# A change to a kernel

A Trainium2 kernel in raw Bass. Each change is traced through the code before it is run; then its result is given, and at the end why.

## The inputs

From the reference program:

~~~python
kernel_name = 'mk_cond_seq_d2_seqx_r8_4e9589'
~~~

The reference program's inputs, by name, type and shape:

~~~text
x: float32 [16, 128, 144]
cond_1152: float32 [16, 144]
L0_cond_w_adaln: float32 [144, 864]
L0_cond_b_adaln: float32 [864]
L0_cond_w_qkv: float32 [144, 432]
L0_cond_b_qkv: float32 [432]
L0_cond_w_proj: float32 [144, 144]
L0_cond_b_proj: float32 [144]
L0_cond_w_gate: float32 [144, 4]
L0_cond_w1: float32 [4, 144, 576]
L0_cond_b1: float32 [4, 576]
L0_cond_w2: float32 [4, 576, 144]
L0_cond_b2: float32 [4, 144]
L1_cond_ln1_w: float32 [144]
L1_cond_ln1_b: float32 [144]
L1_cond_wq: float32 [144, 144]
L1_cond_wk: float32 [144, 144]
L1_cond_wv: float32 [144, 144]
L1_cond_wo: float32 [144, 144]
L1_cond_wo_b: float32 [144]
L1_cond_ln2_w: float32 [144]
L1_cond_ln2_b: float32 [144]
L1_cond_fc1_w: float32 [144, 576]
L1_cond_fc1_b: float32 [576]
L1_cond_fc2_w: float32 [576, 144]
L1_cond_fc2_b: float32 [144]
L1_cond_ada_w: float32 [144, 864]
L1_cond_ada_b: float32 [864]
~~~

## The kernel

This version passes the check below. Parts that the changes do not touch are left out, as marked.

~~~python
from contextlib import ExitStack
import concourse.bass as bass
from concourse import mybir
ALU = mybir.AluOpType
ACT = mybir.ActivationFunctionType
AX = mybir.AxisListType
F32 = mybir.dt.float32
F32R = mybir.dt.float32r
BF16 = mybir.dt.bfloat16
P = 128
BATCH, SEQ, C = 16, 128, 144
HEADS, HD = 16, 9
EXPERTS, HID = 4, 576
SCALE = HD ** -0.5
EPS = (1e-6, 1e-5)
CM = P
CR = C - CM
SLOT = 32
NS = P // SLOT
G = 4
NG = BATCH // G
# ... lines 22 to 28 stand in the diff
MROWS = SROWS + 2
CT = HD * HEADS
ROWS8 = 8 * HEADS
VW = 32
MT0 = EXPERTS * HID // P
MT1 = 5
MSET = (0, 1, 3, 4)
def build(nc, x, cond, w_adaln, b_adaln, w_qkv, b_qkv, w_proj, b_proj, w_gate, w1, b1, w2, b2,
          ln1_w, ln1_b, wq, wk, wv, wo, wo_b, ln2_w, ln2_b, fc1_w, fc1_b, fc2_w, fc2_b,
          ada_w, ada_b, out):
    qk_dram = nc.dram_tensor("qk_scratch", [G, 2, PARTS, CT, SEQ], BF16).ap()
    gate_dram = nc.dram_tensor("gate_scratch", [2, 2, BATCH, C], F32).ap()
    with ExitStack() as ctx:
        def sb(name, shape, dt=F32):
            return ctx.enter_context(nc.sbuf_tensor(name, shape, dt))
# ... lines 44 to 51 stand in the diff
        stats = sb("stats", [P, G, 6])
        msum, mdif, sq2, mean, vdif, vown = [sb(n, [P, G]) for n in
# ... lines 54 to 57 left out
        xn = sb("xn", [P, G, CM])
        xr = sb("xr", [P, G, NS, SLOT])
# ... lines 60 to 69 left out
        lnm = sb("lnm", [P, 4])
        lnr = sb("lnr", [P, 4])
        c_nat = sb("c_nat", [BATCH, C + 1])
        c_tmp = sb("c_tmp", [BATCH, 3 * C])
        cT = sb("cT", [P, BATCH])
        cTr = sb("cTr", [CR + 1, BATCH])
        gates = sb("gates", [BATCH, 2, 2 * C])
# ... lines 77 to 83 left out
        wqk_hi = [sb(f"wqk_hi{l}", [P, 2 * C], F32R) for l in range(2)]
        wqk_lo = [sb(f"wqk_lo{l}", [P, 2 * C], F32R) for l in range(2)]
        wqk_r = [sb(f"wqk_r{l}", [P, 2 * C], F32R) for l in range(2)]
        wv_r = [sb(f"wv_r{l}", [P, C], F32R) for l in range(2)]
        wo_m = [sb(f"wo_m{l}", [P, C]) for l in range(2)]
        wo_r = [sb(f"wo_r{l}", [CR + 1, C]) for l in range(2)]
# ... lines 90 to 101 left out
        w2_sb = sb("w2_sb", [P, EXPERTS * MT1, C])
# ... lines 103 to 105 left out
        hid4 = sb("hid4", [P, GT])
        NA = 6 * C
        ada_m = [hid[:, (2 * l) * NA:(2 * l + 1) * NA] for l in range(2)]
        ada_r = [hid[0:CR + 1, (2 * l + 1) * NA:(2 * l + 2) * NA] for l in range(2)]
        o = 4 * NA
        s1 = hid[:, o:o + N0]
        s1r = hid[:, o + N0:o + 2 * N0]
        o += 2 * N0
        sf = hid[:, o:o + N1]
        sfr = hid[:, o + N1:o + 2 * N1]
        parts = sb("parts", [P, 3, PARTS, GT], BF16)
        resid = sb("resid", [P, GT])
        QA = sb("QA", [P, G, HEADS, SEQ], BF16)
        KA = sb("KA", [P, G, HEADS, SEQ], BF16)
        V = sb("V", [P, G, HEADS, VW])
# ... lines 121 to 156 left out
        def need(eng, name, value):
            if isinstance(value, int) and value <= 0:
                return
            eng.wait_ge(s[name], value)
        def xt(t):
            return xs[:, bass.ds(t * C, C)] if not isinstance(t, int) else xs[:, t * C:(t + 1) * C]
        def col(tile, ph, t):
            return tile[:, ph, t:t + 1] if isinstance(t, int) else tile[:, ph, bass.ds(t, 1)]
        def following(ph, g):
# ... lines 166 to 172 stand in the diff
                own = k < G
                if pos + LEAD < QUADS * G or (own and not last):
                    yield "MAX", pos + LEAD
                if own:
                    yield "SCORE", pos
                if not last and pos in (3, 4, 5):
                    yield "QK_PARTS", pos - 3
                if not last and pos in (5, 8, 12):
                    yield "LOAD", (1, (5, 8, 12).index(pos))
                if pos - 1 < QUADS * G and not (first and pos == 0):
                    yield "PV", pos - 1
                if q == 2 and (k + 1 < G or (own and not last)):
# ... lines 185 to 192 stand in the diff
                if pos == 0:
                    yield "V3", 0
# ... lines 195 to 214 stand in the diff
                    yield "QK", t
                    yield "QK_PARTS", t
                for j in range(G):
                    yield "LOAD", (0, j)
# ... lines 219 to 235 stand in the diff
                    yield "LOGITS", 0
                if not (first and m < 4):
                    yield "UP", m
                if L == 0 and m == 6:
                    yield "LOGITS_T", 0
                if L == 0 and m == 10:
                    yield "MIX", 0
# ... lines 243 to 257 left out
        def phases(eng, setup, attention, mlp):
            def group(order, stage, L, g):
                for what, i in order:
                    if what == "MLP":
                        mlp(*i, L, 0)
                    elif what == "START":
                        attention(*i, L + 1, 0, True)
                    else:
                        stage(what, i, L, g)
            setup()
# ... lines 268 to 274 stand in the diff
                group(mlp_order(L, True, False), mlp, L, 0)
                with eng.Fori(1, NG - 1) as g:
                    group(mlp_order(L, False, False), mlp, L, g)
                group(mlp_order(L, False, True), mlp, L, NG - 1)
        def after(ph, g):
            return (ph + 1, 0) if isinstance(g, int) and g == NG - 1 else (ph, g + 1)
        def inputs_used(eng, ph, g):
            if isinstance(g, int) and g == 0:
                ph, g = ph - 1, NG
# ... lines 284 to 287 left out
        def rows(t):
            return P if t < 2 else 2 * HEADS
# ... lines 290 to 296 left out
        def _(sp):
# ... lines 298 to 301 left out
            def load_ada(L, w, b):
                done = s[f"ld_ada{L}"]
                sp.dma_start(ada_m[L], w[0:CM, :]).then_inc(done, 16)
                sp.dma_start(ada_r[L][0:CR, :], w[CM:C, :]).then_inc(done, 16)
                sp.dma_start(ada_r[L][CR:CR + 1, :], b.unsqueeze(0)).then_inc(done, 16)
            load_ada(0, w_adaln, b_adaln)
            sp.dma_start(sq[0][:, :], w_qkv[0:CM, :]).then_inc(s["ld_qkv0"], 16)
            need(sp, "zeroed", 1)
            for k in range(NS):
# ... lines 311 to 329 stand in the diff
                        sp.dma_start(sqr[1][SLOT * k:SLOT * k + CR, i * C:(i + 1) * C],
                                     w[CM:C, :]).then_inc(s["ld_qkv1"], 16)
                e = w1.rearrange("e c h -> c e h")
# ... lines 333 to 340 stand in the diff
                    sp.dma_start(s1r[a:a + CR, :].rearrange("p (e h) -> p e h", e=EXPERTS),
                                 e[CM:C]).then_inc(s["ld_w1"], 16)
                    sp.dma_start(s1r[a + CR:a + CR + 1, :], b1f).then_inc(s["ld_w1"], 16)
                    sp.dma_start(sgr[a:a + CR, :], w_gate[CM:C, :]).then_inc(s["ld_w1"], 16)
                    sp.dma_start(sfr[a:a + CR, :], fc1_w[CM:C, :]).then_inc(s["ld_f1"], 16)
                    sp.dma_start(sfr[a + CR:a + CR + 1, :], fc1_b.unsqueeze(0)).then_inc(s["ld_f1"], 16)
                half = P // 2
                for e in range(EXPERTS):
                    m, odd = MT1 * e, e % 2
                    sp.dma_start(w2_sb[:, m + odd:m + odd + 4, :],
                                 w2[e, odd * half:odd * half + 4 * P, :].rearrange("(m p) c -> p m c", p=P)
                                 ).then_inc(s["ld_w2"], 16)
                    if odd:
                        sp.dma_start(w2_sb[half:P, m, :], w2[e, 0:half, :]).then_inc(s["ld_w2"], 16)
                    else:
                        sp.dma_start(w2_sb[0:half, m + 4, :], w2[e, 4 * P:HID, :]).then_inc(s["ld_w2"], 16)
                sp.dma_start(b2_sb[:, :, :], b2.partition_broadcast(P)).then_inc(s["ld_w2"], 16)
                sp.dma_start(f2_sb[:, 0:4, :],
                             fc2_w[0:4 * P, :].rearrange("(m p) c -> p m c", p=P)).then_inc(s["ld_w2"], 16)
                sp.dma_start(f2_sb[0:HID - 4 * P, 4, :], fc2_w[4 * P:HID, :]).then_inc(s["ld_w2"], 16)
                sp.dma_start(f2_sb[HID - 4 * P:HID - 4 * P + 1, 4, :],
                             fc2_b.unsqueeze(0)).then_inc(s["ld_w2"], 16)
# ... lines 363 to 375 left out
            def load_qk(a, j):
# ... lines 377 to 385 left out
                for p in range(PARTS):
                    r = p * PARTS * HD
                    sp.dma_start(KA[r:r + PARTS * HD, j, :, :].rearrange("p h t -> p (h t)"),
                                 qk_dram[j, 1, p].rearrange("(d h) t -> d (h t)", h=HEADS)
                                 .partition_broadcast(PARTS)).then_inc(qk_ld[j], 16)
            def load_gate(L, which, g, dst, name, done, count):
                need(sp, done, count)
# ... lines 393 to 411 stand in the diff
                if what == "LOAD":
                    load_qk(a + i[0], i[1])
            def mlp(what, i, L, g):
                m = NG * L + g
                if what == "GATE_LOAD":
                    load_gate(L, 1, g, g_mlp, "g_mlp_ld", "x_mlp", G * m)
                if what == "DOWN" and i == G - 1 and L == 1:
                    need(sp, "x_mlp", G * m + G)
                    t = G * g
                    ov = out.rearrange("b p c -> p b c")
                    dst = ov[:, t:t + G, :] if isinstance(g, int) else ov[:, bass.ds(t, G), :]
# ... lines 423 to 429 stand in the diff
            gp = nc.gpsimd
            gp.memset(ident[:, :], 0.0)
            gp.memset(identb[:, :], 0.0)
            gp.memset(xr[:, :, :, :], 0.0)
            gp.memset(minus_half[:, :], -0.5)
            gp.memset(lnr[:, 0:1], 1.0)
            gp.memset(lnr[:, 1:2], 0.0)
            gp.memset(lnr[:, 2:3], 1.0)
            gp.memset(lnr[:, 3:4], 0.0).then_inc(s["pooled"], 1)
            pool.wait_ge(s["pooled"], 1)
            for m in (ident, identb):
                gp.affine_select(out=m[:, :], in_=m[:, :], compare_op=ALU.not_equal, fill=1.0, base=0,
                                 pattern=[[-1, P]], channel_multiplier=1)
            gp.memset(xr[:, :, :, CR:CR + 1], 1.0).then_inc(s["pooled"], 1)
            gp.memset(V[:, :, :, :], 0.0).then_inc(s["pooled"], 1)
            pool.wait_ge(s["pooled"], 3)
# ... lines 446 to 451 stand in the diff
                                 ALU.subtract).then_inc(s["split_s"], 1)
                pool.wait_ge(s["split_s"], 3 * n + 1)
                for i in range(2):
                    a = SLOT * (2 * i + 1)
                    gp.tensor_tensor(rest[a:a + SLOT, :], srcr[a:a + SLOT, :],
                                     rest[a:a + SLOT, :].bitcast(F32),
                                     ALU.subtract).then_inc(s["split_s"], 1)
                    pool.wait_ge(s["split_s"], 3 * n + 2 + i)
            def inverse_deviation(ph, g):
                n = NG * ph + g
                need(pool, "aggr_s", n + 1)
                gp.tensor_tensor(rstd[:, :], var_eps[:, :], minus_half[:, :],
                                 ALU.pow).then_inc(s["rstd_s"], 1)
# ... lines 465 to 469 left out
            def attention(what, i, L, g, start=False):
# ... lines 471 to 483 left out
            def mlp(what, i, L, g):
# ... lines 485 to 490 left out
                for j in range(G):
# ... lines 492 to 494 left out
                    wcol = cw[:, j, :].unsqueeze(2).to_broadcast([P, EXPERTS, C])
                    need(pool, "b2_s", 3 * t - 1)
                    gp.tensor_tensor(bw[:, :, :], b2_sb[:, :, :], wcol, ALU.mult).then_inc(s["b2_s"], 1)
                    need(pool, "b2_s", 3 * t + 1)
                    gp.tensor_tensor(bw2[:, :, :], bw[:, 0:2, :], bw[:, 2:4, :],
                                     ALU.add).then_inc(s["b2_s"], 1)
                    need(pool, "b2_s", 3 * t + 2)
# ... lines 502 to 508 stand in the diff
            def h_main(ph, g):
                n = NG * ph + g
                inputs_used(act, ph, g)
                if isinstance(n, int) and n == 0:
                    act.wait_ge(s["mod_read"], 1)
                need(act, "T_done", 2 * n + 1)
                for j in range(G):
                    t = G * g + j
                    last = sc.activation(h32[:, j * SEQ:(j + 1) * SEQ], PREP[:, j * SEQ:(j + 1) * SEQ],
                                         ACT.Identity, bias=col(b_main, ph, t), scale=col(a_main, ph, t))
                last.then_inc(s["h_main"], 1)
            def h_round(ph, g, rest):
                n = NG * ph + g
                if rest:
                    need(act, "h_rest", n + 1)
                    sc.copy(hR[:, :], r32[:, :]).then_inc(s["r_hi"], 1)
# ... lines 525 to 536 stand in the diff
                sc.copy(parts[0:n, t, 1, :], resid[0:n, :]).then_inc(s["part_b"], 1)
            def v_out(a, k):
                need(act, "v_mm", 2 * a + k + 1)
                if isinstance(a, int) and a == 0 and k == 0:
                    act.wait_ge(s["pooled"], 4)
                if k == 0:
                    need(act, "pv_mm", 16 * (a - 1) + 12)
                    sc.copy(V[:, 0:G - 1, :, 0:HD].rearrange("p j h d -> p (j h) d"),
                            PREP[:, 0:(G - 1) * C].rearrange("p (h d) -> p h d", d=HD)
                            ).then_inc(s["v_ready"], 1)
                else:
                    need(act, "v3_ready", a)
                    sc.copy(v_last[:, :], PREP[:, 0:C]).then_inc(s["v_ready"], 1)
# ... lines 550 to 554 left out
            def m_out(B, j):
                need(act, "mt_mm", B + 1)
                need(act, "m_ld", 16 * B)
                sc.copy(mT[:, :], SMALL[0:2 * HEADS, 0:SEQ // 2].bitcast(BF16)).then_inc(s["mt_c"], 1)
# ... lines 559 to 565 left out
            def o_out(B, j):
                need(act, "pv_mm", 4 * B + 4)
                need(act, "o_T", B)
                sc.copy(osb[:, :], bank[O_BANK[j % 2]][:, :]).then_inc(s["o_ev"], 1)
            def a_out(B, o_bank):
                need(act, "a_T", B + 1)
                need(act, "proj_mm", B)
                sc.copy(aT[:, :], o_bank[:, 0:SEQ])
                sc.copy(aTr[:, :], o_bank[0:CR + 1, SEQ:2 * SEQ]).then_inc(s["a_c"], 1)
            def gates_out(L):
# ... lines 576 to 589 stand in the diff
                if what == "SCORE":
                    exp_quad(16 * a + i, i % 2)
# ... lines 592 to 595 left out
                if what == "ATT_T":
                    a_out(G * a + i, bank[O_BANK[i % 2]])
                if what == "V":
# ... lines 599 to 601 left out
                if what == "H_MAIN":
                    h_main(*after(2 * L, g))
# ... lines 604 to 613 stand in the diff
                        act.wait_ge(s["ld_w1"], 16 * (2 + 3 * NS))
                        sc.copy(w1_hi[:, :], s1)
                        sc.copy(w1_r[:, :], s1r).then_inc(s["wsplit"], 1)
                    if g == NG - 1 and what == "GATE_LOAD":
                        act.wait_ge(s["ld_f1"], 16 * (1 + 2 * NS))
                        for dst, src in ((wg_hi[:, :], sg[:, :]), (wg_r[:, :], sgr[:, :]),
                                         (f1_hi[:, :], sf), (f1_r[:, :], sfr)):
                            last = sc.copy(dst, src)
                        last.then_inc(s["wsplit"], 1)
            def mlp(what, i, L, g):
                if what == "LOGITS":
                    need(act, "gl_mm", g + 1)
                    need(act, "lg_T", g)
                    sc.copy(lgT[:, :], SMALL[0:EXPERTS, :]).then_inc(s["gl_c"], 1)
# ... lines 628 to 635 left out
                if what == "UP" and L == 1:
# ... lines 637 to 641 left out
                    dst = hid[:, i * GT:(i + 1) * GT] if i < 4 else hid4[0:n, :]
                    sc.activation(dst, bank[i % 4][0:n, :], ACT.Gelu).then_inc(s["f1_gelu"], 1)
                if what == "MIX":
                    need(act, "gate_e", g + 1)
                    sc.activation(ex[:, :, :], dl[:, :, :], ACT.Exp).then_inc(s["gate_x"], 1)
                if what == "H_MAIN":
                    h_main(*after(2 * L + 1, g))
                if what in ("H_REST", "H_SPLIT"):
                    h_round(*after(2 * L + 1, g), what == "H_SPLIT")
            def start():
                setup()
# ... lines 653 to 658 stand in the diff
            v = nc.vector
            done = [0]
# ... lines 661 to 664 left out
            def weights(L):
                dve.wait_ge(s["ld_qkv%d" % L], NQKV[L])
                for src, dst in ((sq[L], wp32), (sqr[L], wr32)):
                    sv = src[:, 0:2 * C].rearrange("p (w h d) -> p w d h", w=2, d=HD)
                    for w in range(2):
                        v.tensor_copy(dst[:, w * ROWS8:(w + 1) * ROWS8].rearrange("p (d h) -> p d h", d=8),
                                      sv[:, w, 0:8, :])
                    last = v.tensor_copy(dst[:, 2 * ROWS8:2 * C].rearrange("p (w h) -> p w h", w=2),
                                         sv[:, :, 8, :])
                step(last)
                v.tensor_copy(wqk_hi[L][:, :], wp32[:, :])
                v.tensor_copy(wqk_r[L][:, :], wr32[:, :])
                step(v.tensor_copy(wv_r[L][:, :], sqr[L][:, 2 * C:3 * C]))
                v.tensor_tensor(wqk_lo[L][:, :], wp32[:, :], wqk_hi[L][:, :].bitcast(F32), ALU.subtract)
                for k in (1, 3):
                    a, b = SLOT * k, SLOT * (k + 1)
                    v.tensor_tensor(wqk_r[L][a:b, :], wr32[a:b, :], wqk_r[L][a:b, :].bitcast(F32),
                                    ALU.subtract)
                    last = v.tensor_tensor(wv_r[L][a:b, :], sqr[L][a:b, 2 * C:3 * C],
                                           wv_r[L][a:b, :].bitcast(F32), ALU.subtract)
# ... lines 685 to 694 stand in the diff
                    shr, sclr = bk[:, 64 + 32 * i:80 + 32 * i], bk[:, 80 + 32 * i:96 + 32 * i]
                    v.tensor_scalar(a_main[:, ph, :], scl, 1.0, None, ALU.add)
                    v.tensor_copy(b_main[:, ph, :], sh)
                    v.tensor_scalar(a_rest[:, ph, :], sclr, mask[:, 0:1], mask[:, 1:2], ALU.mult, ALU.add)
                    step(v.tensor_scalar(b_rest[:, ph, :], shr, mask[:, 0:1], None, ALU.mult))
                    if L == 1:
                        for a, b, ln in ((a_main, b_main, lnm), (a_rest, b_rest, lnr)):
                            step(v.scalar_tensor_tensor(b[:, ph, :], a[:, ph, :], ln[:, 2 * i + 1:2 * i + 2],
                                                        b[:, ph, :], ALU.mult, ALU.add))
                            step(v.tensor_scalar(a[:, ph, :], a[:, ph, :], ln[:, 2 * i:2 * i + 1], None,
                                                 ALU.mult))
                v.tensor_copy(c_tmp[:, 0:1], c_tmp[:, C:C + 1]).then_inc(s["mod_read"], 1)
            def norm(ph, g):
# ... lines 708 to 728 left out
                v.scalar_tensor_tensor(vdif[:, :], mdif[:, :], 0.25, mdif[:, :], ALU.mult, ALU.mult)
                v.tensor_scalar(vown[:, :], sq2[:, :], 1.0 / C, EPS[ph // 2], ALU.mult,
# ... lines 731 to 736 stand in the diff
                    dve.wait_ge(s["pooled"], 2)
                for j in range(G):
                    x_ = xt(G * g + j)
                    v.tensor_scalar(xn[:, j, :], x_[:, 0:CM], mean[:, j:j + 1], rstd[:, j:j + 1],
                                    ALU.subtract, ALU.mult)
                    last = v.tensor_scalar(xr[:, j, :, 0:CR],
                                           x_[:, CM:C].unsqueeze(1).to_broadcast([P, NS, CR]),
                                           mean[:, j:j + 1], rstd[:, j:j + 1], ALU.subtract, ALU.mult)
                last.then_inc(s["normed"], 1)
            def h_rest(ph, g):
# ... lines 747 to 749 left out
                for j in range(G):
                    t = G * g + j
                    last = v.tensor_scalar(r32[:, j * SEQ:(j + 1) * SEQ], PREP[:, j * SEQ:(j + 1) * SEQ],
                                           col(a_rest, ph, t), col(b_rest, ph, t), ALU.mult, ALU.add)
                last.then_inc(s["h_rest"], 1)
            def h_split(ph, g):
                n = NG * ph + g
                need(dve, "h_hi", n + 1)
                v.tensor_tensor(hlo[:, :], h32[:, :], hhi[:, :].bitcast(F32), ALU.subtract)
                need(dve, "r_hi", n + 1)
# ... lines 760 to 770 stand in the diff
                if q == 0:
                    need(dve, "msplit", 2 * B)
                v.tensor_reduce(mx[:, HQ * q:HQ * (q + 1)],
                                bank[S_BANK[q % 2]][:, :].rearrange("p (h k) -> p h k", k=SEQ),
# ... lines 775 to 835 left out
            def experts_residual(g, j, pair):
# ... lines 837 to 842 left out
                for e in (2 * pair, 2 * pair + 1):
# ... lines 844 to 846 left out
                    src = bank[O_BANK[e // 2]][:, (e % 2) * C:(e % 2 + 1) * C]
# ... lines 848 to 867 left out
            def setup():
                v.memset(sqr[0][:, :], 0.0)
                v.memset(sqr[1][:, :], 0.0).then_inc(s["zeroed"], 1)
                v.memset(c_nat[:, C:C + 1], 1.0)
                step(v.memset(mask[:, :], 0.0))
# ... lines 873 to 892 stand in the diff
                a = NG * L + g
# ... lines 894 to 912 stand in the diff
                    attention_residual(a + i // G, G * g + i, B + i, i % G, bank[O_BANK[i % 2]])
# ... lines 914 to 919 stand in the diff
                    h_split(*after(2 * L + 1, g))
                if what == "LOGITS_T":
# ... lines 922 to 931 left out
        def _(pe):
            te = nc.tensor
            def transposes(ph, g, rest):
# ... lines 935 to 940 left out
                for j in range(G):
                    src = xr[:, j, :, :].rearrange("p s c -> p (s c)") if rest else xn[:, j, :]
                    last = te.transpose(PREP[:, j * SEQ:(j + 1) * SEQ], src, ident[:, :])
                last.then_inc(s["T_done"], 1)
            def product(dst, hi, lo, rest, cols):
                te.matmul(dst, lo[:, cols], hhi[:, :], start=True, stop=False)
# ... lines 947 to 959 stand in the diff
                else:
                    need(pe, "v_ready", 2 * a + 1)
                for c, j in enumerate(((0, 1, 2), (3,))[k]):
                    dst, tok = PREP[:, c * C:(c + 1) * C], slice(j * SEQ, (j + 1) * SEQ)
                    te.matmul(dst, h32[:, tok], sq[L][:, 2 * C:3 * C], start=True, stop=False)
                    last = te.matmul(dst, hR[:, tok], wv_r[L][:, :], start=False, stop=True)
# ... lines 966 to 1001 left out
            def max_T(B):
                need(pe, "msplit", 2 * B + 2)
                need(pe, "mt_c", B)
                te.transpose(SMALL[0:2 * HEADS, 0:SEQ // 2].bitcast(BF16),
                             mp[:, :, :].rearrange("p s h -> p (s h)"), identb[:, :]).then_inc(s["mt_mm"], 1)
            def att_T(B, o_bank):
                need(pe, "an_s", B + 1)
                te.transpose(o_bank[:, 0:SEQ], an[:, 0:CM], ident[:, :])
                te.transpose(o_bank[0:CR + 1, SEQ:2 * SEQ], an[:, CM:C + 1], ident[:, :]).then_inc(s["a_T"], 1)
            def project(L, B, o_bank):
                need(pe, "a_c", B + 1)
# ... lines 1013 to 1045 stand in the diff
                if L == 1 and start and what == "MAX" and i == 0:
                    need(pe, "gelu", MT0 * NG)
                    need(pe, "gate_s", 4 * NG)
# ... lines 1049 to 1058 stand in the diff
                    need(pe, "v_ready", 2 * a + 2)
                    transposes(*after(2 * L, g), False)
                if what == "H_REST":
# ... lines 1062 to 1074 stand in the diff
                    scores_T(B + i // QUADS, i // QUADS % G, i % QUADS)
                if what == "PV":
                    weigh(a + i // (QUADS * G), B + i // QUADS, i // QUADS % G, i % QUADS)
                if what == "OUT_T":
                    out_T(B + i, bank[O_BANK[i % 2]])
# ... lines 1080 to 1097 left out
            def down_experts(g, j, pair):
# ... lines 1099 to 1103 left out
                for e in (2 * pair, 2 * pair + 1):
                    dst = bank[O_BANK[pair]][:, (e % 2) * C:(e % 2 + 1) * C]
# ... lines 1106 to 1110 left out
            def down(g, j):
# ... lines 1112 to 1115 left out
                dst = bank[O_BANK[j % 2]][:, 0:C]
                for m in range(MT1):
                    n = P if m < 4 else HID - 4 * P + 1
                    src = hid[:, m * GT + j * SEQ:m * GT + (j + 1) * SEQ] if m < 4 \
# ... lines 1120 to 1122 left out
            def mlp(what, i, L, g):
# ... lines 1124 to 1173 left out
~~~

## The check

Each version is built for the chip and then run in the instruction-level simulator with its race detector on. The run must end, and the outputs must be finite and agree with the reference within bounds. A version can fail by a data race, a semaphore race, a deadlock, NaN or inf, wrong values, a read of memory that it has not written, or a refusal by the build. The simulator fills memory that was never written with NaN and refuses most reads of bytes that still belong to an earlier tile.

## Change 1, to the kernel above

~~~diff
--- before.py
+++ after.py
@@ -22,7 +22,7 @@
 GT = G * SEQ
 QUADS = 4
 HQ = HEADS // QUADS
-AHEAD = 2
+AHEAD = 3
 LEAD = 6
 PARTS = 3
 SROWS = PARTS * PARTS * HD
@@ -44,8 +44,10 @@
         def sem(name):
             return ctx.enter_context(nc.semaphore(name))
         bank = [ctx.enter_context(nc.psum_tensor(f"bank{i}", [P, 512], F32)) for i in range(8)]
-        MOD_BANK = (0, 3)
         S_BANK, ST_BANK, O_BANK, PREP, SMALL = (0, 1), (2, 3), (4, 5), bank[6], bank[7]
+        MOD_BANK = (bank[0][:, 0:P], PREP[:, 0:P])
+        GATE_BANK = (bank[4][:, 0:2 * C], PREP[:, P:P + 2 * C])
+        START_BANK = (PREP, bank[1], bank[2])
         xs = sb("xs", [P, BATCH * C])
         ident = sb("ident", [P, P])
         identb = sb("identb", [P, P], BF16)
@@ -166,7 +168,7 @@
             if isinstance(g, int) and g == NG - 1:
                 return (ph + 1, 0) if ph < 3 else None
             return ph, g + 1
-        def attention_order(first, last):
+        def attention_order(first, last, mod_too=False):
             tail = mlp_prefix(last)
             for pos in range(0 if first else -AHEAD, QUADS * (G + 1) if last else QUADS * G - AHEAD):
                 k, q = pos // QUADS, pos % QUADS
@@ -185,8 +187,11 @@
                     yield "MAX_T", k + 1
                 if not (first and k < 1) and q > 0:
                     yield ("OUT_T", "ATT_T", "PROJ")[q - 1], k - 1
+                if pos == -3:
+                    yield "V", (0, 1)
+                    yield "NORM", 1
                 if pos == -2:
-                    yield "NORM", 1
+                    yield "NORM_APPLY", 1
                 if pos == -1:
                     yield "LOAD", (0, 3)
                     yield "H_MAIN", 1
@@ -195,20 +200,23 @@
                     yield "H_REST", 1
                 if pos == 1:
                     yield "H_SPLIT", 1
-                if pos == 5:
+                if pos == 3:
                     yield "GATE_LOAD", 0
                 if not last and pos in (2, 3, 4):
                     yield "QK", pos - 2
-                if not last and pos in (12, 13):
-                    yield "V", (1, pos - 12)
+                if not last and pos == 12:
+                    yield "V", (1, 0)
+                if mod_too and 7 <= pos < 7 + MOD_STEPS:
+                    yield "MOD", pos - 7
                 if not own:
                     yield from tail[q]
+        MOD_STEPS = 5
         def mlp_prefix(last):
             if not last:
                 return None
             return [[("MLP", s_) for s_ in part] for part in
-                    (OVERLAP[0:3], OVERLAP[3:4], OVERLAP[4:5], OVERLAP[5:])]
-        OVERLAP = [("GATE_LOAD", 0), ("NORM", 1), ("UP", 0), ("UP", 1), ("UP", 2), ("UP", 3)]
+                    (OVERLAP[0:4], OVERLAP[4:5], OVERLAP[5:6], OVERLAP[6:])]
+        OVERLAP = [("GATE_LOAD", 0), ("NORM", 1), ("NORM_APPLY", 1), ("UP", 0), ("UP", 1), ("UP", 2), ("UP", 3)]
         def attention_start(L):
             if L == 0:
                 for t in range(3):
@@ -219,17 +227,20 @@
                 yield "V", (0, 0)
                 yield "V", (0, 1)
             yield "NORM", 1
+            yield "NORM_APPLY", 1
             for p in range(LEAD):
                 yield "MAX", p
                 if p == 2:
                     yield "H_MAIN", 1
                 if p == 3:
                     yield "MAX_T", 0
+            yield "STARTED", 0
         def mlp_order(L, first, last):
             if not first:
                 yield "GATE_LOAD", 0
                 if not (last and L == 1):
                     yield "NORM", 1
+                    yield "NORM_APPLY", 1
             tiles = MT0 if L == 0 else MT1
             for m in range(tiles):
                 if L == 0 and m == 4:
@@ -268,7 +279,7 @@
             for L in range(2):
                 for what, i in attention_start(L):
                     attention(what, i, L, 0, True)
-                group(attention_order(True, False), attention, L, 0)
+                group(attention_order(True, False, mod_too=L == 0), attention, L, 0)
                 with eng.Fori(1, NG - 1) as g:
                     group(attention_order(False, False), attention, L, g)
                 group(attention_order(False, True), attention, L, NG - 1)
@@ -311,19 +322,19 @@
                 sp.dma_start(sqr[0][SLOT * k:SLOT * k + CR, :], w_qkv[CM:C, :]).then_inc(s["ld_qkv0"], 16)
                 sp.dma_start(sqr[0][SLOT * k + CR:SLOT * k + CR + 1, :],
                              b_qkv.unsqueeze(0)).then_inc(s["ld_qkv0"], 16)
-            load_ada(1, ada_w, ada_b)
-            need(sp, "pooled", 1)
-            for i, v in enumerate((ln1_w, ln1_b, ln2_w, ln2_b)):
-                sp.dma_start(lnm[:, i:i + 1], v[0:CM].unsqueeze(1)).then_inc(s["ld_ln"], 16)
-                for k in range(NS):
-                    sp.dma_start(lnr[SLOT * k:SLOT * k + CR, i:i + 1],
-                                 v[CM:C].unsqueeze(1)).then_inc(s["ld_ln"], 16)
             sp.dma_start(xd[:, G:], xv[:, G:]).then_inc(s["ld_x"], 16)
-            for L, (w, b) in enumerate(((w_proj, b_proj), (wo, wo_b))):
-                sp.dma_start(wo_m[L][:, :], w[0:CM, :]).then_inc(s["ld_wo"], 16)
-                sp.dma_start(wo_r[L][0:CR, :], w[CM:C, :]).then_inc(s["ld_wo"], 16)
-                sp.dma_start(wo_r[L][CR:CR + 1, :], b.unsqueeze(0)).then_inc(s["ld_wo"], 16)
             def load_late():
+                for L, (w, b) in enumerate(((w_proj, b_proj), (wo, wo_b))):
+                    sp.dma_start(wo_m[L][:, :], w[0:CM, :]).then_inc(s["ld_wo"], 16)
+                    sp.dma_start(wo_r[L][0:CR, :], w[CM:C, :]).then_inc(s["ld_wo"], 16)
+                    sp.dma_start(wo_r[L][CR:CR + 1, :], b.unsqueeze(0)).then_inc(s["ld_wo"], 16)
+                load_ada(1, ada_w, ada_b)
+                need(sp, "pooled", 1)
+                for i, v in enumerate((ln1_w, ln1_b, ln2_w, ln2_b)):
+                    sp.dma_start(lnm[:, i:i + 1], v[0:CM].unsqueeze(1)).then_inc(s["ld_ln"], 16)
+                    for k in range(NS):
+                        sp.dma_start(lnr[SLOT * k:SLOT * k + CR, i:i + 1],
+                                     v[CM:C].unsqueeze(1)).then_inc(s["ld_ln"], 16)
                 for i, w in enumerate((wq, wk, wv)):
                     sp.dma_start(sq[1][:, i * C:(i + 1) * C], w[0:CM, :]).then_inc(s["ld_qkv1"], 16)
                     for k in range(NS):
@@ -333,8 +344,7 @@
                 sp.dma_start(s1.rearrange("p (e h) -> p e h", e=EXPERTS), e[0:CM]).then_inc(s["ld_w1"], 16)
                 sp.dma_start(sg[:, :], w_gate[0:CM, :]).then_inc(s["ld_w1"], 16)
                 sp.dma_start(sf, fc1_w[0:CM, :]).then_inc(s["ld_f1"], 16)
-                need(sp, "zeroed", 2)
-                need(sp, "pooled", 4)
+                need(sp, "pooled", 5)
                 b1f = b1.rearrange("e h -> (e h)").unsqueeze(0)
                 for k in range(NS):
                     a = SLOT * k
@@ -393,19 +403,20 @@
                 src = gate_dram[L, which, bass.ds(G * g, G), :] if not isinstance(g, int) \
                     else gate_dram[L, which, G * g:G * (g + 1), :]
                 sp.dma_start(dst[:, :, :], src.partition_broadcast(P)).then_inc(s[name], 16)
-            def setup():
-                load_late()
+            def store_gates(L):
+                need(sp, "gate_c", 2 * L + 2)
+                sp.dma_start(gate_dram[L].rearrange("w b c -> b w c"),
+                             gates[:, L, :].rearrange("b (w c) -> b w c", w=2)).then_inc(s["gate_st"], 16)
+                need(sp, "gate_st", 16 * (L + 1))
             def attention(what, i, L, g, start=False):
                 a = NG * L + g
                 if what == "GATE_LOAD":
                     load_gate(L, 0, g, g_att, "g_att_ld", "x_att", G * a)
-                if start and what == "MAX" and i == LEAD - 1 and L == 0:
-                    for l in range(2):
-                        need(sp, "gate_c", 2 * l + 2)
-                        sp.dma_start(gate_dram[l].rearrange("w b c -> b w c"),
-                                     gates[:, l, :].rearrange("b (w c) -> b w c", w=2)
-                                     ).then_inc(s["gate_st"], 16)
-                    need(sp, "gate_st", 32)
+                if L == 0 and what == "STARTED":
+                    store_gates(0)
+                    load_late()
+                if what == "MOD" and i == MOD_STEPS - 1:
+                    store_gates(1)
                 nxt = a if start else a + 1
                 if what == "QK_PARTS":
                     store_parts(nxt, i)
@@ -423,7 +434,7 @@
                     src = xs[:, t * C:(t + G) * C] if isinstance(g, int) \
                         else xs[:, bass.ds(t * C, G * C)]
                     sp.dma_start(dst, src.rearrange("p (b c) -> p b c", c=C)).then_inc(s["st_out"], 16)
-            phases(sp, setup, attention, mlp)
+            phases(sp, lambda: None, attention, mlp)
             sp.wait_ge(s["st_out"], 16 * NG)
         @block.gpsimd
         def _(pool):
@@ -446,6 +457,10 @@
             gp.memset(V[:, :, :, HD:HD + 1], 1.0)
             gp.memset(sgr[:, :], 0.0)
             gp.memset(beat[:, :, :, :], 0.0)
+            gp.memset(s1r, 0.0)
+            gp.memset(sfr, 0.0)
+            gp.memset(w2_sb[:, MT1 - 1:MT1 + 1, :], 0.0)
+            gp.memset(w2_sb[:, 3 * MT1 - 1:3 * MT1 + 1, :], 0.0)
             gp.memset(an[:, C:C + 1], 1.0).then_inc(s["pooled"], 1)
             def split(n, hi, lo, rest, src, srcr):
                 gp.tensor_tensor(lo[:, :], src, hi[:, :].bitcast(F32),
@@ -502,7 +517,13 @@
                     need(pool, "acc_s", 4 * (t - 2) + 1)
                     gp.tensor_tensor(bias2[:, j % 2, :], bw2[:, 0, :], bw2[:, 1, :],
                                      ALU.add).then_inc(s["b2_s"], 1)
-            phases(pool, lambda: inverse_deviation(0, 0), attention, mlp)
+            def setup():
+                inverse_deviation(0, 0)
+                pool.wait_ge(s["pooled"], 4)
+                pool.wait_ge(s["rstd_s"], 1)
+                gp.memset(KA[64:96, :, :, :], -1.0).then_inc(s["pooled"], 1)
+                pool.wait_ge(s["pooled"], 5)
+            phases(pool, setup, attention, mlp)
         @block.scalar
         def _(act):
             sc = nc.scalar
@@ -525,12 +546,12 @@
                 else:
                     need(act, "h_main", n + 1)
                     sc.copy(hhi[:, :], h32[:, :]).then_inc(s["h_hi"], 1)
-            def part_a(a, t):
+            def part_a(a, t, src):
                 n = P if t < 2 else 2 * HEADS
                 if t == 0:
                     need(act, "scr_w", 192 * a)
                 need(act, "qk_mm", 3 * a + t + 1)
-                sc.copy(parts[0:n, t, 0, :], PREP[0:n, :]).then_inc(s["part_a"], 1)
+                sc.copy(parts[0:n, t, 0, :], src[0:n, :]).then_inc(s["part_a"], 1)
             def part_b(a, t):
                 n = P if t < 2 else 2 * HEADS
                 need(act, "part_r", 3 * a + t + 1)
@@ -576,14 +597,13 @@
                 act.wait_ge(s["mod_mm"], 3 * L + 3)
                 for w in range(2):
                     sc.copy(gates[:, L, w * C:(w + 1) * C],
-                            bank[O_BANK[L]][0:BATCH, w * C:(w + 1) * C]).then_inc(s["gate_c"], 1)
+                            GATE_BANK[L][0:BATCH, w * C:(w + 1) * C]).then_inc(s["gate_c"], 1)
             def setup():
                 act.wait_ge(s["ld_c"], 16)
                 sc.activation(c_tmp[:, C:2 * C], c_nat[:, 0:C], ACT.Exp, scale=-1.0).then_inc(s["silu"], 1)
                 act.wait_ge(s["cond_T"], 1)
                 sc.copy(cT[:, :], SMALL[:, 0:BATCH])
                 sc.copy(cTr[:, :], SMALL[0:CR + 1, BATCH:2 * BATCH]).then_inc(s["cond_c"], 1)
-                gates_out(0)
             def attention(what, i, L, g, start=False):
                 a = NG * L + g
                 nxt = a if start else a + 1
@@ -604,10 +624,10 @@
                 if what in ("H_REST", "H_SPLIT"):
                     h_round(*after(2 * L, g), what == "H_SPLIT")
                 if what == "QK":
-                    part_a(nxt, i)
+                    part_a(nxt, i, START_BANK[i] if start else PREP)
                 if what == "QK_PARTS":
                     part_b(nxt, i)
-                if start and what == "MAX" and i == LEAD - 1 and L == 0:
+                if what == "MOD" and i == MOD_STEPS - 1:
                     gates_out(1)
                 if L == 0 and not start and isinstance(g, int):
                     if g == 0 and what == "QK_PARTS" and i == 2:
@@ -653,6 +673,7 @@
                 h_main(0, 0)
                 h_round(0, 0, False)
                 h_round(0, 0, True)
+                gates_out(0)
             phases(act, start, attention, mlp)
         @block.vector
         def _(dve):
@@ -685,10 +706,10 @@
                 last.then_inc(s["qk_weights"], 1)
                 dve.wait_ge(s["qk_weights"], L + 1)
             def modulation(L):
-                dve.wait_ge(s["mod_mm"], 3 * L + 1)
+                dve.wait_ge(s["mod_mm"], 1 if L == 0 else 6)
                 if L == 1:
                     dve.wait_ge(s["ld_ln"], NLN)
-                bk = bank[MOD_BANK[L]]
+                bk = MOD_BANK[L]
                 for i in range(2):
                     ph = 2 * L + i
                     sh, scl = bk[:, 32 * i:32 * i + 16], bk[:, 32 * i + 16:32 * i + 32]
@@ -731,6 +752,8 @@
                                 ALU.add).then_inc(s["vars_s"], 1)
                 need(dve, "vars_s", n + 1)
                 v.tensor_tensor(var_eps[:, :], vdif[:, :], vown[:, :], ALU.add).then_inc(s["aggr_s"], 1)
+            def norm_apply(ph, g):
+                n = NG * ph + g
                 need(dve, "rstd_s", n + 1)
                 need(dve, "T_done", 2 * n)
                 if isinstance(n, int) and n == 0:
@@ -760,11 +783,11 @@
                 half = slice(2 * SLOT, P)
                 v.tensor_tensor(hR[half, :], r32[half, :], hR[half, :].bitcast(F32),
                                 ALU.subtract).then_inc(s["h_ready"], 1)
-            def part_r(a, t):
+            def part_r(a, t, src):
                 n = P if t < 2 else 2 * HEADS
                 need(dve, "part_a", 3 * a + t + 1)
                 need(dve, "part_c", 3 * a + t)
-                v.tensor_tensor(resid[0:n, :], PREP[0:n, :], parts[0:n, t, 0, :],
+                v.tensor_tensor(resid[0:n, :], src[0:n, :], parts[0:n, t, 0, :],
                                 ALU.subtract).then_inc(s["part_r"], 1)
             def row_max(B, q):
                 need(dve, "s_mm", 4 * B + q + 1)
@@ -873,20 +896,16 @@
                 for k in range(NS):
                     v.memset(mask[SLOT * k:SLOT * k + CR, 0:1], 1.0)
                     v.memset(mask[SLOT * k:SLOT * k + CR + 1, 1:2], 1.0)
-                v.memset(KA[64:96, :, :, :], -1.0)
-                v.memset(hid4[64:65, :], 1.0)
-                v.memset(w2_sb[:, MT1 - 1:MT1 + 1, :], 0.0)
-                v.memset(w2_sb[:, 3 * MT1 - 1:3 * MT1 + 1, :], 0.0)
-                v.memset(s1r, 0.0)
-                v.memset(sfr, 0.0).then_inc(s["zeroed"], 1)
                 dve.wait_ge(s["silu"], 1)
                 step(v.tensor_scalar(c_tmp[:, 0:C], c_tmp[:, C:2 * C], 1.0, None, ALU.add))
                 step(v.reciprocal(c_tmp[:, 2 * C:3 * C], c_tmp[:, 0:C]))
                 v.tensor_tensor(c_nat[:, 0:C], c_nat[:, 0:C], c_tmp[:, 2 * C:3 * C],
                                 ALU.mult).then_inc(s["silu"], 1)
                 norm(0, 0)
+                norm_apply(0, 0)
                 modulation(0)
                 weights(0)
+                v.memset(hid4[64:65, :], 1.0)
                 h_rest(0, 0)
                 h_split(0, 0)
             def attention(what, i, L, g, start=False):
@@ -894,19 +913,21 @@
                 B = G * a
                 if what == "NORM":
                     norm(*after(2 * L, g))
+                if what == "NORM_APPLY":
+                    norm_apply(*after(2 * L, g))
                 if what == "H_REST":
                     h_rest(*after(2 * L, g))
                 if what == "H_SPLIT":
                     h_split(*after(2 * L, g))
                 if what == "QK":
-                    part_r(a if start else a + 1, i)
+                    part_r(a if start else a + 1, i, START_BANK[i] if start else PREP)
                 if what == "MAX":
                     row_max(B + i // QUADS, i % QUADS)
                     if i % QUADS == QUADS - 1:
                         max_split(B + i // QUADS)
-                    if start and i == LEAD - 1 and L == 0:
-                        modulation(1)
-                        weights(1)
+                if what == "MOD" and i == MOD_STEPS - 1:
+                    modulation(1)
+                    weights(1)
                 if what == "OUT_T":
                     normalise(B + i, bank[O_BANK[i % 2]])
                 if what == "PROJ":
@@ -914,6 +935,8 @@
             def mlp(what, i, L, g):
                 if what == "NORM":
                     norm(*after(2 * L + 1, g))
+                if what == "NORM_APPLY":
+                    norm_apply(*after(2 * L + 1, g))
                 if what == "H_REST":
                     h_rest(*after(2 * L + 1, g))
                 if what == "H_SPLIT":
@@ -947,13 +970,14 @@
                 te.matmul(dst, hi[:, cols], hlo[:, :], start=False, stop=False)
                 te.matmul(dst, rest[:, cols], hR[:, :], start=False, stop=False)
                 return te.matmul(dst, hi[:, cols], hhi[:, :], start=False, stop=True)
-            def qk(ph, g, a, L, t):
+            def qk(ph, g, a, L, t, dst):
                 if t == 0:
                     need(pe, "h_ready", NG * ph + g + 1)
                     need(pe, "qk_weights", L + 1)
-                need(pe, "part_r", 3 * a + t)
+                if dst is PREP:
+                    need(pe, "part_r", 3 * a + t)
                 cols = slice(t * ROWS8, (t + 1) * ROWS8 if t < 2 else 2 * C)
-                product(PREP[0:rows(t), :], wqk_hi[L], wqk_lo[L], wqk_r[L], cols).then_inc(s["qk_mm"], 1)
+                product(dst[0:rows(t), :], wqk_hi[L], wqk_lo[L], wqk_r[L], cols).then_inc(s["qk_mm"], 1)
             def values(a, L, k):
                 if k == 0:
                     need(pe, "part_r", 3 * a + 3)
@@ -1013,33 +1037,38 @@
                 te.matmul(o_bank[:, 0:C], aTr[:, :], wo_r[L][:, :], start=True, stop=False)
                 te.matmul(o_bank[:, 0:C], aT[:, :], wo_m[L][:, :], start=False,
                           stop=True).then_inc(s["proj_mm"], 1)
-            def modulation(L):
+            def modulation(L, steps):
                 pe.wait_ge(s[f"ld_ada{L}"], NADA)
-                bk = bank[MOD_BANK[L]]
+                bk = MOD_BANK[L]
                 def modulate(dst, lo, n):
                     te.matmul(dst, ada_m[L][:, lo:lo + n], cT[:, :], start=True, stop=False)
                     return te.matmul(dst, ada_r[L][:, lo:lo + n], cTr[:, :], start=False, stop=True)
-                for i, k in enumerate(MSET):
-                    modulate(bk[:, 16 * i:16 * i + 16], k * C, CM)
-                    for n in range(NS):
-                        last = modulate(bk[SLOT * n:SLOT * (n + 1), 64 + 16 * i:80 + 16 * i],
-                                        k * C + CM, SLOT)
-                last.then_inc(s["mod_mm"], 1)
-                for w, k in enumerate((2, 5)):
-                    dst = bank[O_BANK[L]][0:BATCH, w * C:(w + 1) * C]
-                    te.matmul(dst, cT[:, :], ada_m[L][:, k * C:(k + 1) * C], start=True, stop=False)
-                    te.matmul(dst, cTr[:, :], ada_r[L][:, k * C:(k + 1) * C], start=False,
-                              stop=True).then_inc(s["mod_mm"], 1)
+                for i in steps:
+                    if i < len(MSET):
+                        k = MSET[i]
+                        modulate(bk[:, 16 * i:16 * i + 16], k * C, CM)
+                        for n in range(NS):
+                            last = modulate(bk[SLOT * n:SLOT * (n + 1), 64 + 16 * i:80 + 16 * i],
+                                            k * C + CM, SLOT)
+                        if i == len(MSET) - 1:
+                            last.then_inc(s["mod_mm"], 1)
+                        continue
+                    for w, k in enumerate((2, 5)):
+                        dst = GATE_BANK[L][0:BATCH, w * C:(w + 1) * C]
+                        te.matmul(dst, cT[:, :], ada_m[L][:, k * C:(k + 1) * C], start=True, stop=False)
+                        te.matmul(dst, cTr[:, :], ada_r[L][:, k * C:(k + 1) * C], start=False,
+                                  stop=True).then_inc(s["mod_mm"], 1)
             def setup():
-                pe.wait_ge(s["pooled"], 4)
+                pe.wait_ge(s["pooled"], 2)
                 pe.wait_ge(s["silu"], 2)
                 te.transpose(SMALL[:, 0:BATCH], c_nat[:, 0:CM], ident[0:BATCH, 0:BATCH])
                 te.transpose(SMALL[0:CR + 1, BATCH:2 * BATCH], c_nat[:, CM:C + 1],
                              ident[0:BATCH, 0:BATCH]).then_inc(s["cond_T"], 1)
                 pe.wait_ge(s["cond_c"], 1)
-                modulation(0)
+                modulation(0, range(4))
                 transposes(0, 0, False)
                 transposes(0, 0, True)
+                modulation(0, (4,))
             def attention(what, i, L, g, start=False):
                 a = NG * L + g
                 B = G * a
@@ -1049,10 +1078,8 @@
                 if L == 1 and what == "PV" and i == 0 and isinstance(g, int) and g == 0:
                     need(pe, "acc_s", 4 * BATCH)
                 if L == 0 and isinstance(g, int) and g == 0 and not start:
-                    if what == "SCORE" and i == 1:
-                        need(pe, "mod_read", 2)
                     if what == "PV" and i == 0:
-                        need(pe, "gate_c", 4)
+                        need(pe, "gate_c", 2)
                     if what == "PROJ" and i == 0:
                         need(pe, "ld_wo", 16 * 6)
                 if what == "H_MAIN":
@@ -1062,13 +1089,17 @@
                     transposes(*after(2 * L, g), True)
                 if what == "QK":
                     if start:
-                        qk(2 * L, g, a, L, i)
+                        qk(2 * L, g, a, L, i, START_BANK[i])
                     else:
-                        qk(2 * L, g + 1, a + 1, L, i)
+                        qk(2 * L, g + 1, a + 1, L, i, PREP)
                 if what == "V":
+                    if L == 0 and isinstance(g, int) and g == 0 and i == (1, 0):
+                        need(pe, "mod_read", 2)
+                        need(pe, "gate_c", 4)
                     values(a + i[0], L, i[1])
-                    if start and L == 0 and i[1] == 1:
-                        modulation(1)
+                if what == "MOD":
+                    need(pe, "part_r", 3 * (a + 2))
+                    modulation(1, (i,))
                 if what == "MAX":
                     scores(a + i // (QUADS * G), B + i // QUADS, i // QUADS % G, i % QUADS)
                 if what == "SCORE":
~~~

### Trace

1. The hunks in order.
- `AHEAD = 3`: trips cover pos 0..12, -3..12, -3..19.
- `MOD_BANK`, `GATE_BANK`, `START_BANK`: layer 1 modulation and gates both go to PREP (bank 6); starting QK goes to PREP, bank 1, bank 2.
- Orders: V (·,1) moves to pos -3, NORM splits into NORM and NORM_APPLY, GATE_LOAD goes to pos 3, MOD is at pos 7..11 of the first trip with L=0, STARTED is added.
- SP: `wo`, `load_ada(1)` and `ld_ln` go into `load_late`, run at STARTED; `store_gates` is split by layer.
- Pool: memsets of `s1r`, `sfr`, `w2_sb` and KA[64:96]; `pooled` reaches 5.
- ACT and DVE: a source argument for `part_a`/`part_r`, `gates_out` moved, `modulation(1)` waits `mod_mm` 6, `norm_apply` added.
- PE: `qk` destination, stepped `modulation`, `pooled` 2, waits moved.

2. Do the positions still tile? The first trip gives SCORE 0..12, the next -3..12. With B advanced by 4, -3 is old 13, so none is lost. MAX runs 0..5 in the start, 6..18 in trip 0, then 3 of the next trip, which is old 19. PV reaches 11, then -4, which is old 12. Parities hold: -3 % 2 = 1 = 13 % 2. OUT_T at pos -3 has k = -1, so index -2, formerly 2; `O_BANK[i % 2]` agrees. The last trip keeps its upper bound 20. Tiling holds.

3. Can V (·,0) or V (·,1) block? At pos 12 ACT needs `pv_mm` 16*(a-1)+12, which is 12 for a=1. PV 11 is yielded at pos 12 before V, so 12 is reachable. V (0,1) at pos -3 has PE waiting `v_ready` 2a+1 from the previous pos 12, and `h32` is not rewritten until H_MAIN at pos -1. This occupies the slot old pos 13 had. Closed.

4. NORM at -3, NORM_APPLY at -2. Pool takes NORM after `aggr_s`; DVE waits `rstd_s` n+1 in `norm_apply`, with `n` defined again there. Every NORM of the orders is paired with a NORM_APPLY, OVERLAP included, and DVE handles both names in both stages. Writing `mean` at -3 comes after the preceding apply, whose `normed` update `norm` waits for. Closed.

5. GATE_LOAD at pos 3. SP waits `x_att` G*a. The fourth residual of the earlier group is PROJ -1, q=3, k=0, pos 3, yielded before GATE_LOAD. It needs the old gate only. The next residual is PROJ 0 at pos 7. SP stalls but no cycle arises.

6. Starting QK in banks 1 and 2. For L=0 nothing used them earlier. MAX 1 writes bank 1 again; is `part_r`'s read complete? Scores use QA/KA loaded from `parts`, whose third part follows `part_r`, so the data chain orders them. For t=0 `dst is PREP` keeps the `part_r` wait; `values` waits `part_r` 3a+3.

7. For L=1 the starting QK follows MLP tiles in banks m%4: tile 17 used bank 1, tile 14 bank 2. The yields of START are left out. However QK waits `h_ready`, whose inputs pass through ACT's `h_main` after `inputs_used`. That must be queued after the last UP, hence behind the last Gelu on ACT, which the Trainium skill gives as strict FIFO. No printed line contradicts it.

8. Pool's new memsets. Counts: 1 `lnr`, 2 `xr` ones, 3 V, 4 `an`, 5 KA. SP waits `pooled` 5 before `s1r`, `sfr` and `w2_sb` loads, so the removed `zeroed` 2 is covered. PE's wait drops to 2: `ident` precedes that increment. The `an` ones column is covered by ACT's `pooled` 4 before the first `v_ready`, which PE waits on.

9. KA[64:96] overlaps loads, since rows reach 3*27 = 81. LOAD (0,j) runs on SP before `load_late`, so SP's own `pooled` 5 comes too late. What orders memset and load? DVE no longer does. `part_c` is neither ACT's nor DVE's in the printed lines; if it is Pool's, Pool passes `pool.wait_ge(s["pooled"], 5)` first, and parts are stored after it. That body is left out; the added wait at the end of Pool setup fits this chain.

10. `load_late` after STARTED: `store_gates(0)` needs `gate_c` 2, which ACT gives in its start. `wo` comes first; PE asks `ld_wo` 96 at PROJ 0, pos 7. `load_ada(1)` feeds MOD at pos 7. ACT's `ld_w1` wait at pos 5 depends on SP's `load_late`, which itself waits `gate_c` 2 and `pooled` 5. At pos 11 `store_gates(1)` waits `gate_c` 4, met by ACT. No circle.

11. MOD on PREP. PE waits `part_r` 6, meaning QK 0..2 of group 1 (pos 2..4) are read out; `part_r` waits `part_a`, so ACT is done too. `mod_mm` counts 1 and 3 for L=0, 4 and 6 for L=1. DVE waits 6, so it does not read bank 6 while PE writes gates there. V (1,0) at pos 12 waits `mod_read` 2 and `gate_c` 4. Columns: 0..127 and 128..415, within 512. Groups are sequential, so each start/stop pair closes before the next clear.

12. Both ACT `gates_out(1)` and DVE `modulation(1)` read bank 6 after `mod_mm` 6, ACT on partitions 0..15. Nothing orders these two reads. The Trainium skill (PSUM page) says even read against read collides on the chip in one bank and quadrant. Bytes are disjoint and neither writes, so a byte-ordering detector has no conflict; whether the simulator reports read-read meetings no printed line states.

13. Layer 0 split: bank 0 holds modulation, bank 4 gates. PV 0 waits `gate_c` 2 before bank 4 is reused; scores on bank 0 follow DVE's read through `h_rest`. The removed SCORE wait guarded bank 3, no longer used for modulation.

14. Weighing: schedule, counts and most orderings close. The riskiest access is the pair of unordered reads of PREP, whose only writes are closed by `mod_mm` 6 before and by `mod_read` 2 with `gate_c` 4 after. A reported bank conflict there is the leading possible failure; the KA chain comes second. The forecast is a pass, with that reserve.

Verdict before the run: it passes the check (chance of passing: 63 in 100).

### Result

The version failed with a data race.

~~~text
PsumBankConflict: PSUM bank conflict (core 0): DVE READ(bank6) and the earlier Activation READ(bank6) both use PSUM bank 6, partitions 0-31, and nothing orders them: the earlier instruction is Activation instruction #62 and engine DVE is only synchronized with Activation instructions through #59.
Prior Instruction I-976 : ACT TensorCopy out=[dt.float32@gates_set+432:[[576, 16], [1, 144]]] in=[dt.float32@bank6_set+272:[[512, 16], [1, 144]]]  update:S[gate_c]++1
Current Instruction I-2511 : DVE TensorScalarPtr wait:S[ld_ln]>=320 out=[dt.float32@a_main_set+32:[[64, 128], [1, 16]]] in=[dt.float32@bank6_set+16:[[512, 128], [1, 16]], 1] op0=AluOpType.add reverse0=False op1=AluOpType.bypass reverse1=False apply_transpose=False is_tensor_scalar_addr=False is_scalar_tensor_tensor=False is_tensor_tensor_scan=False negate_second_output=False 
~~~

## Trying a fix

Step 12 found this: the Activation read into `gates` (#62, updating `gate_c`) and the DVE read into `a_main` share bank 6, partitions 0-31; DVE knows Activation only through #59. `modulation(1)` must wait `gate_c` 4, both copies' count, before its first PREP read.

~~~diff
--- before.py
+++ after.py
@@ -710,4 +710,5 @@
                 if L == 1:
                     dve.wait_ge(s["ld_ln"], NLN)
+                    dve.wait_ge(s["gate_c"], 4)
                 bk = MOD_BANK[L]
                 for i in range(2):
~~~

`gate_c` reaches 2 in `gates_out(0)` and 4 only after both layer 1 copies, so every DVE read of PREP in `modulation(1)` follows them. Activation's `gates_out(1)` needs PE's `mod_mm` 6 and DVE work queued before MOD, so no circle is visible. Layer 0 uses banks 0 and 4 and needs no such wait. The remaining risk is a later fault in the moved loads or the starting QK banks of layer 1, through left-out lines. Chance of passing: 82 in 100.

The patched version passed the check.

The run confirms that the one wait on `gate_c` 4 orders the two reads and that the moved loads, the KA memset and the starting QK banks pass the check; the version was not run on a chip. The patch cures the fault. It gives up the overlap of DVE's `modulation(1)` with ACT's layer 1 gate copies and keeps every part of the change. That ACT needs only DVE work queued before MOD rests partly on left-out lines.

## Why change 1 failed

The deciding rule, in the message and in the Trainium skill's PSUM page alike, goes by bank and quadrant, reads against reads included, so disjoint columns do not help. Before the change layer 1 modulation lay in bank 3 and its gates in `bank[O_BANK[L]]`, bank 5, so the two reads never shared a bank.

A chip can be harmed: the same page gives ScalarE-read with VectorE-read collisions as error 1004 with mostly wrong data when the accesses overlap.

The trace in hindsight. Step 12 found the very pair: "Nothing orders these two reads." It then leaned on "a byte-ordering detector has no conflict", although, as the step itself says, no printed line states whether the simulator reports read-read meetings. The PSUM page cited in the same step counts read against read at disjoint columns of one bank and quadrant. Step 14 kept that reserve and still forecast a pass.

Step 11 is right that `mod_mm` 6 keeps DVE from reading while PE writes gates. It does not say that the same value releases ACT, which step 12 does: the wait closes the pair of PE and DVE and leaves the pair of ACT and DVE open. The later `mod_read` 2 and `gate_c` 4 on PE hold only PE's next write.

Step 14's second concern, the KA memset against its loads, is not touched by the repair; the patched version has the same lines and passed, which settles nothing about a chip.

To carry over. When a change moves results read by ScalarE and VectorE into one PSUM bank, check that some chain of waits orders the two readers wherever they touch the same quadrant of that bank, even if both only read and their columns are disjoint.
